# Pool embedding-lookup loop: first block peeled out, slot waits gathered ahead of the per-block index copy

A Trainium2 kernel in raw Bass, reviewed for correctness before it was run.

## The reference

~~~python
import numpy as np
import jax
import jax.numpy as jnp
def _softmax(x, axis=-1):
    return jax.nn.softmax(x, axis=axis)
def _gelu(x):
    return jax.nn.gelu(x, approximate=True)
def _silu(x):
    return jax.nn.silu(x)
def _sigmoid(x):
    return jax.nn.sigmoid(x)
def _layernorm(x, axis=-1, eps=1e-05):
    m = jnp.mean(x, axis=axis, keepdims=True)
    v = jnp.var(x, axis=axis, keepdims=True)
    return (x - m) / jnp.sqrt(v + eps)
def _scatter_add(tgt, idx, src, axis=0):
    return tgt.at[idx].add(src)
def _segment_sum(src, seg, n):
    return jax.ops.segment_sum(src, seg, n)
kernel_name = 'mk_dlrm_tower_d1_rec_r8_01dc1e'
def setup_inputs(seed: int=0):
    np.random.seed(seed)
    _w = jnp.asarray
    def _rec_inputs():
        import jax
        import jax.numpy as jnp
        _tk = jax.random.key(seed)
        dense_ctx = jax.random.normal(jax.random.fold_in(_tk, 190), (1024, 16), jnp.float32)
        ids = jnp.stack([jax.random.randint(jax.random.fold_in(_tk, 200 + f), (1024,), 0, v, jnp.int32) for f, v in enumerate([125000, 1250, 1000, 125000, 125000, 1250, 12500, 1250, 1000, 1000, 1250, 125000, 1250, 12500, 1250, 1250, 1000, 1000, 12500, 125000, 125000, 1250, 125000, 125000, 12500, 125000, 125000, 125000, 12500, 125000, 12500, 1000])], axis=1)
        tbl_0 = 0.05 * jax.random.normal(jax.random.fold_in(_tk, 500 + 0), (125000, 16), jnp.float32)
        tbl_1 = 0.05 * jax.random.normal(jax.random.fold_in(_tk, 500 + 1), (1250, 16), jnp.float32)
        tbl_2 = 0.05 * jax.random.normal(jax.random.fold_in(_tk, 500 + 2), (1000, 16), jnp.float32)
        tbl_3 = 0.05 * jax.random.normal(jax.random.fold_in(_tk, 500 + 3), (125000, 16), jnp.float32)
        tbl_4 = 0.05 * jax.random.normal(jax.random.fold_in(_tk, 500 + 4), (125000, 16), jnp.float32)
        tbl_5 = 0.05 * jax.random.normal(jax.random.fold_in(_tk, 500 + 5), (1250, 16), jnp.float32)
        tbl_6 = 0.05 * jax.random.normal(jax.random.fold_in(_tk, 500 + 6), (12500, 16), jnp.float32)
        tbl_7 = 0.05 * jax.random.normal(jax.random.fold_in(_tk, 500 + 7), (1250, 16), jnp.float32)
        tbl_8 = 0.05 * jax.random.normal(jax.random.fold_in(_tk, 500 + 8), (1000, 16), jnp.float32)
        tbl_9 = 0.05 * jax.random.normal(jax.random.fold_in(_tk, 500 + 9), (1000, 16), jnp.float32)
        tbl_10 = 0.05 * jax.random.normal(jax.random.fold_in(_tk, 500 + 10), (1250, 16), jnp.float32)
        tbl_11 = 0.05 * jax.random.normal(jax.random.fold_in(_tk, 500 + 11), (125000, 16), jnp.float32)
        tbl_12 = 0.05 * jax.random.normal(jax.random.fold_in(_tk, 500 + 12), (1250, 16), jnp.float32)
        tbl_13 = 0.05 * jax.random.normal(jax.random.fold_in(_tk, 500 + 13), (12500, 16), jnp.float32)
        tbl_14 = 0.05 * jax.random.normal(jax.random.fold_in(_tk, 500 + 14), (1250, 16), jnp.float32)
        tbl_15 = 0.05 * jax.random.normal(jax.random.fold_in(_tk, 500 + 15), (1250, 16), jnp.float32)
        tbl_16 = 0.05 * jax.random.normal(jax.random.fold_in(_tk, 500 + 16), (1000, 16), jnp.float32)
        tbl_17 = 0.05 * jax.random.normal(jax.random.fold_in(_tk, 500 + 17), (1000, 16), jnp.float32)
        tbl_18 = 0.05 * jax.random.normal(jax.random.fold_in(_tk, 500 + 18), (12500, 16), jnp.float32)
        tbl_19 = 0.05 * jax.random.normal(jax.random.fold_in(_tk, 500 + 19), (125000, 16), jnp.float32)
        tbl_20 = 0.05 * jax.random.normal(jax.random.fold_in(_tk, 500 + 20), (125000, 16), jnp.float32)
        tbl_21 = 0.05 * jax.random.normal(jax.random.fold_in(_tk, 500 + 21), (1250, 16), jnp.float32)
        tbl_22 = 0.05 * jax.random.normal(jax.random.fold_in(_tk, 500 + 22), (125000, 16), jnp.float32)
        tbl_23 = 0.05 * jax.random.normal(jax.random.fold_in(_tk, 500 + 23), (125000, 16), jnp.float32)
        tbl_24 = 0.05 * jax.random.normal(jax.random.fold_in(_tk, 500 + 24), (12500, 16), jnp.float32)
        tbl_25 = 0.05 * jax.random.normal(jax.random.fold_in(_tk, 500 + 25), (125000, 16), jnp.float32)
        tbl_26 = 0.05 * jax.random.normal(jax.random.fold_in(_tk, 500 + 26), (125000, 16), jnp.float32)
        tbl_27 = 0.05 * jax.random.normal(jax.random.fold_in(_tk, 500 + 27), (125000, 16), jnp.float32)
        tbl_28 = 0.05 * jax.random.normal(jax.random.fold_in(_tk, 500 + 28), (12500, 16), jnp.float32)
        tbl_29 = 0.05 * jax.random.normal(jax.random.fold_in(_tk, 500 + 29), (125000, 16), jnp.float32)
        tbl_30 = 0.05 * jax.random.normal(jax.random.fold_in(_tk, 500 + 30), (12500, 16), jnp.float32)
        tbl_31 = 0.05 * jax.random.normal(jax.random.fold_in(_tk, 500 + 31), (1000, 16), jnp.float32)
        _rk = jax.random.fold_in(_tk, 7)
        W_top1 = 0.0606339 * jax.random.normal(jax.random.fold_in(_tk, 801), (272, 512), jnp.float32)
        W_top2 = 0.0441942 * jax.random.normal(jax.random.fold_in(_tk, 802), (512, 256), jnp.float32)
        W_top3 = 0.0625 * jax.random.normal(jax.random.fold_in(_tk, 803), (256, 1), jnp.float32)
        b_top1 = jnp.zeros((512,), jnp.float32)
        b_top2 = jnp.zeros((256,), jnp.float32)
        return (dense_ctx, ids, tbl_0, tbl_1, tbl_2, tbl_3, tbl_4, tbl_5, tbl_6, tbl_7, tbl_8, tbl_9, tbl_10, tbl_11, tbl_12, tbl_13, tbl_14, tbl_15, tbl_16, tbl_17, tbl_18, tbl_19, tbl_20, tbl_21, tbl_22, tbl_23, tbl_24, tbl_25, tbl_26, tbl_27, tbl_28, tbl_29, tbl_30, tbl_31, W_top1, b_top1, W_top2, b_top2, W_top3)
    dense_ctx, ids, tbl_0, tbl_1, tbl_2, tbl_3, tbl_4, tbl_5, tbl_6, tbl_7, tbl_8, tbl_9, tbl_10, tbl_11, tbl_12, tbl_13, tbl_14, tbl_15, tbl_16, tbl_17, tbl_18, tbl_19, tbl_20, tbl_21, tbl_22, tbl_23, tbl_24, tbl_25, tbl_26, tbl_27, tbl_28, tbl_29, tbl_30, tbl_31, W_top1, b_top1, W_top2, b_top2, W_top3 = _rec_inputs()
    def _L0_rec_setup():
        import jax, jax.numpy as jnp
        import numpy as np
        NUM_FIELDS = 32
        EMBED_DIM = 16
        BATCH = 512
        CROSS_SIZES = [128, 128, 128]
        def _cin_forward(x, Ws, bs):
            x0 = x
            h = x
            xs = []
            n_layers = len(Ws)
            for i in range(n_layers):
                B, F, E = x0.shape
                G = h.shape[1]
                z = (x0[:, :, None, :] * h[:, None, :, :]).reshape(B, F * G, E)
                y = jax.nn.relu(jnp.einsum('oc,bce->boe', Ws[i], z) + bs[i][None, :, None])
                if i != n_layers - 1:
                    half = y.shape[1] // 2
                    x_keep, h = (y[:, :half, :], y[:, half:, :])
                else:
                    x_keep, h = (y, y)
                xs.append(x_keep)
            return jnp.sum(jnp.concatenate(xs, axis=1), axis=2)
        key = jax.random.key(seed)
        ks = jax.random.split(key, 8)
        x = jax.random.normal(ks[0], (BATCH, NUM_FIELDS, EMBED_DIM), dtype=jnp.float32)
        prev = NUM_FIELDS
        inp = {'x': x}
        for i, cs in enumerate(CROSS_SIZES):
            in_ch = NUM_FIELDS * prev
            scale = 1.0 / np.sqrt(in_ch)
            inp[f'W{i}'] = jax.random.uniform(ks[1 + 2 * i], (cs, in_ch), dtype=jnp.float32, minval=-scale, maxval=scale)
            inp[f'b{i}'] = jax.random.uniform(ks[2 + 2 * i], (cs,), dtype=jnp.float32, minval=-scale, maxval=scale)
            prev = cs // 2
        return inp
    _L0_rec_all = _L0_rec_setup()
    _L0_rec_in = {k: v for k, v in _L0_rec_all.items() if k in ('W0', 'b0', 'W1', 'b1', 'W2', 'b2')}
    del _L0_rec_all
    return {'dense_ctx': dense_ctx, 'ids': ids, 'tbl_0': tbl_0, 'tbl_1': tbl_1, 'tbl_2': tbl_2, 'tbl_3': tbl_3, 'tbl_4': tbl_4, 'tbl_5': tbl_5, 'tbl_6': tbl_6, 'tbl_7': tbl_7, 'tbl_8': tbl_8, 'tbl_9': tbl_9, 'tbl_10': tbl_10, 'tbl_11': tbl_11, 'tbl_12': tbl_12, 'tbl_13': tbl_13, 'tbl_14': tbl_14, 'tbl_15': tbl_15, 'tbl_16': tbl_16, 'tbl_17': tbl_17, 'tbl_18': tbl_18, 'tbl_19': tbl_19, 'tbl_20': tbl_20, 'tbl_21': tbl_21, 'tbl_22': tbl_22, 'tbl_23': tbl_23, 'tbl_24': tbl_24, 'tbl_25': tbl_25, 'tbl_26': tbl_26, 'tbl_27': tbl_27, 'tbl_28': tbl_28, 'tbl_29': tbl_29, 'tbl_30': tbl_30, 'tbl_31': tbl_31, 'W_top1': W_top1, 'b_top1': b_top1, 'W_top2': W_top2, 'b_top2': b_top2, 'W_top3': W_top3, 'L0_rec_W0': _L0_rec_in['W0'], 'L0_rec_b0': _L0_rec_in['b0'], 'L0_rec_W1': _L0_rec_in['W1'], 'L0_rec_b1': _L0_rec_in['b1'], 'L0_rec_W2': _L0_rec_in['W2'], 'L0_rec_b2': _L0_rec_in['b2']}
def reference(dense_ctx, ids, tbl_0, tbl_1, tbl_2, tbl_3, tbl_4, tbl_5, tbl_6, tbl_7, tbl_8, tbl_9, tbl_10, tbl_11, tbl_12, tbl_13, tbl_14, tbl_15, tbl_16, tbl_17, tbl_18, tbl_19, tbl_20, tbl_21, tbl_22, tbl_23, tbl_24, tbl_25, tbl_26, tbl_27, tbl_28, tbl_29, tbl_30, tbl_31, W_top1, b_top1, W_top2, b_top2, W_top3, L0_rec_W0, L0_rec_b0, L0_rec_W1, L0_rec_b1, L0_rec_W2, L0_rec_b2):
    import jax
    import jax.numpy as jnp
    def _L0_rec_ref(x, W0, b0, W1, b1, W2, b2):
        import jax, jax.numpy as jnp
        import numpy as np
        NUM_FIELDS = 32
        EMBED_DIM = 16
        BATCH = 512
        CROSS_SIZES = [128, 128, 128]
        def _cin_forward(x, Ws, bs):
            x0 = x
            h = x
            xs = []
            n_layers = len(Ws)
            for i in range(n_layers):
                B, F, E = x0.shape
                G = h.shape[1]
                z = (x0[:, :, None, :] * h[:, None, :, :]).reshape(B, F * G, E)
                y = jax.nn.relu(jnp.einsum('oc,bce->boe', Ws[i], z) + bs[i][None, :, None])
                if i != n_layers - 1:
                    half = y.shape[1] // 2
                    x_keep, h = (y[:, :half, :], y[:, half:, :])
                else:
                    x_keep, h = (y, y)
                xs.append(x_keep)
            return jnp.sum(jnp.concatenate(xs, axis=1), axis=2)
        return _cin_forward(x, [W0, W1, W2], [b0, b1, b2])
    e = jnp.stack([tbl_0[ids[:, 0]], tbl_1[ids[:, 1]], tbl_2[ids[:, 2]], tbl_3[ids[:, 3]], tbl_4[ids[:, 4]], tbl_5[ids[:, 5]], tbl_6[ids[:, 6]], tbl_7[ids[:, 7]], tbl_8[ids[:, 8]], tbl_9[ids[:, 9]], tbl_10[ids[:, 10]], tbl_11[ids[:, 11]], tbl_12[ids[:, 12]], tbl_13[ids[:, 13]], tbl_14[ids[:, 14]], tbl_15[ids[:, 15]], tbl_16[ids[:, 16]], tbl_17[ids[:, 17]], tbl_18[ids[:, 18]], tbl_19[ids[:, 19]], tbl_20[ids[:, 20]], tbl_21[ids[:, 21]], tbl_22[ids[:, 22]], tbl_23[ids[:, 23]], tbl_24[ids[:, 24]], tbl_25[ids[:, 25]], tbl_26[ids[:, 26]], tbl_27[ids[:, 27]], tbl_28[ids[:, 28]], tbl_29[ids[:, 29]], tbl_30[ids[:, 30]], tbl_31[ids[:, 31]]], axis=1)
    z = _L0_rec_ref(e, L0_rec_W0, L0_rec_b0, L0_rec_W1, L0_rec_b1, L0_rec_W2, L0_rec_b2)
    z = z.reshape(z.shape[0], -1)
    h = jnp.concatenate([z, dense_ctx], axis=1)
    h = jnp.maximum(h @ W_top1 + b_top1, 0.0)
    h = jnp.maximum(h @ W_top2 + b_top2, 0.0)
    y = h @ W_top3
    return y
_drawn_inputs = setup_inputs
def setup_inputs(seed=0):
    import zlib
    import numpy as np
    out = dict(_drawn_inputs(seed))
    spreads = {'b_top1': (0.0, 0.356), 'b_top2': (0.0, 0.402)}
    factors = {'tbl_0': 8.0,
     'tbl_1': 8.0,
     'tbl_2': 8.0,
     'tbl_3': 8.0,
     'tbl_4': 8.0,
     'tbl_5': 8.0,
     'tbl_6': 8.0,
     'tbl_7': 8.0,
     'tbl_8': 8.0,
     'tbl_9': 8.0,
     'tbl_10': 8.0,
     'tbl_11': 8.0,
     'tbl_12': 8.0,
     'tbl_13': 8.0,
     'tbl_14': 8.0,
     'tbl_15': 8.0,
     'tbl_16': 8.0,
     'tbl_17': 8.0,
     'tbl_18': 8.0,
     'tbl_19': 8.0,
     'tbl_20': 8.0,
     'tbl_21': 8.0,
     'tbl_22': 8.0,
     'tbl_23': 8.0,
     'tbl_24': 8.0,
     'tbl_25': 8.0,
     'tbl_26': 8.0,
     'tbl_27': 8.0,
     'tbl_28': 8.0,
     'tbl_29': 8.0,
     'tbl_30': 8.0,
     'tbl_31': 8.0,
     'L0_rec_W0': 8.0,
     'L0_rec_W1': 8.0,
     'L0_rec_W2': 8.0,
     'L0_rec_b0': 4.936,
     'L0_rec_b1': 7.234,
     'L0_rec_b2': 7.274}
    for name, (base, spread) in spreads.items():
        noise = np.random.default_rng([zlib.crc32(name.encode()), seed]).standard_normal(out[name].shape)
        drawn = base * np.exp(spread * noise) if base else spread * noise
        out[name] = jnp.asarray(drawn.astype(out[name].dtype))
    for name, factor in factors.items():
        out[name] = (out[name] * factor).astype(out[name].dtype)
    return out
~~~

## The kernel before

This version passed the check below.

~~~python
from contextlib import ExitStack
import concourse.bass as bass
from concourse import mybir
ALU = mybir.AluOpType
ACT = mybir.ActivationFunctionType
F32 = mybir.dt.float32
I32 = mybir.dt.int32
U32 = mybir.dt.uint32
P = 128
FIELDS = 32
EMBED = 16
HALF = 64
QUAD = 4
COLS = QUAD * P
TILES_PER_BLOCK = EMBED // QUAD
GROUP = 4
CHUNKS = FIELDS * HALF // P
GROUPS = CHUNKS // GROUP
RING = 4
XROWS = FIELDS + FIELDS // 2
DENSE = 16
TOP1, TOP2 = 512, 256
def number(t):
    return TILES_PER_BLOCK * t[0] + t[1]
def after(t, n):
    return (t[0], t[1] + n)
def uses_of_parity(t):
    return TILES_PER_BLOCK // 2 * t[0] + t[1] // 2 + 1
PER_SLOT = 2 * GROUPS + 2
def entry0(t):
    first = isinstance(t[0], int) and number(t) == 0
    return 0 if first else PER_SLOT * number(t) - GROUPS
def entry1(t):
    return PER_SLOT * number(t) + 2
def entry2(t, tiles):
    last = isinstance(t[0], int) and number(t) == tiles - 1
    return PER_SLOT * number(t) + 2 * GROUPS - (2 if last else 0)
def ring(entry_of, k, *more):
    return entry_of((0, k), *more) % RING
def dlrm_tower(nc, dense_ctx, ids, tables, w_top1, b_top1, w_top2, b_top2, w_top3,
               w0, b0, w1, b1, w2, b2, xcols, out):
    batch = ids.shape[0]
    BLOCKS = batch // P
    TILES = BLOCKS * TILES_PER_BLOCK
    assert PER_SLOT * TILES_PER_BLOCK % RING == 0 and len(tables) == FIELDS
    with ExitStack() as ctx:
        def sb(name, shape, dt=F32):
            return ctx.enter_context(nc.sbuf_tensor(name, shape, dt))
        def ps(name, shape):
            return ctx.enter_context(nc.psum_tensor(name, shape, F32))
        def sem(name):
            return ctx.enter_context(nc.semaphore(name))
        w0T = sb("w0T", [P, GROUP, P])
        w0T_tail = sb("w0T_tail", [FIELDS, P])
        w1T = sb("w1T", [P, CHUNKS, P])
        w2T = sb("w2T", [P, CHUNKS, P])
        wt1 = sb("wt1", [P, 2, TOP1])
        wt1_dense = sb("wt1_dense", [DENSE, TOP1])
        wt2 = sb("wt2", [P, TOP1 // P, TOP2])
        wt3 = sb("wt3", [P, TOP2 // P])
        ident = sb("ident", [P, P])
        bias0 = sb("bias0", [P, 1])
        bias1 = sb("bias1", [P, 1])
        bias_sum = sb("bias_sum", [P, 2])
        neg_bias = sb("neg_bias", [P, 2])
        bias_all = sb("bias_all", [P, 2])
        bt1 = sb("bt1", [P, TOP1 // P])
        bt2 = sb("bt2", [P, TOP2 // P])
        ids_sb = sb("ids_sb", [P, BLOCKS, FIELDS], I32)
        ids_now = sb("ids_now", [P, FIELDS], I32)
        looked_up = sb("looked_up", [P, FIELDS, EMBED])
        emb = sb("emb", [P, EMBED, GROUP, FIELDS])
        xrows = sb("xrows", [XROWS, COLS])
        shifted = sb("shifted", [P, GROUP, COLS])
        shifted_tail = sb("shifted_tail", [FIELDS, COLS])
        spread = [sb(f"spread{p}", [P, CHUNKS, COLS]) for p in range(2)]
        prod = [sb(f"prod{r}", [P, GROUP, COLS]) for r in range(RING)]
        acc_kept = sb("acc_kept", [P, COLS])
        acc_last = sb("acc_last", [P, COLS])
        fold_kept = sb("fold_kept", [P, COLS // 2])
        fold_last = sb("fold_last", [P, COLS // 2])
        z_kept = sb("z_kept", [P, batch])
        z_last = sb("z_last", [P, batch])
        denseT = sb("denseT", [DENSE, batch])
        y0 = ps("y0", [P, COLS])
        y1 = ps("y1", [P, COLS])
        y2 = ps("y2", [P, COLS])
        h0 = ps("h0", [P, COLS])
        h1 = ps("h1", [P, COLS])
        xT = ps("xT", [P, COLS])
        prep = [ps(f"prep{n}", [P, GROUP, P]) for n in range(2)]
        s_ids = sem("s_ids")
        s_w0 = sem("s_w0")
        s_w1 = sem("s_w1")
        s_w2 = sem("s_w2")
        s_dense = sem("s_dense")
        s_biases = sem("s_biases")
        s_top_w = sem("s_top_w")
        s_ones = sem("s_ones")
        s_ident = sem("s_ident")
        s_neg = sem("s_neg")
        s_sym = sem("s_sym")
        s_turned = sem("s_turned")
        s_stored = sem("s_stored")
        s_now = sem("s_now")
        s_block = sem("s_block")
        s_looked = sem("s_looked")
        s_emb = sem("s_emb")
        s_xT = sem("s_xT")
        s_xrows = sem("s_xrows")
        s_xcols = sem("s_xcols")
        s_shifted = sem("s_shifted")
        s_spread = [[sem(f"s_spread{p}{g}") for g in range(GROUPS)] for p in range(2)]
        s_made = sem("s_made")
        s_used = sem("s_used")
        s_h0 = sem("s_h0")
        s_h1 = sem("s_h1")
        s_sum0 = sem("s_sum0")
        s_sum1 = sem("s_sum1")
        s_sum2 = sem("s_sum2")
        s_fold = sem("s_fold")
        s_z = sem("s_z")
        s_top = sem("s_top")
        s_relu = sem("s_relu")
        s_row = sem("s_row")
        s_out = sem("s_out")
        w0_raw = prod[0][:, 0:2, :].rearrange("p a b -> p (a b)")
        w0_wide = prod[1][:, :, :].rearrange("p a b -> p (a b)")
        w0_dist = spread[1][:, 0:2, :].rearrange("p a b -> p (a b)")
        w1_raw = prod[2][:, :, :].rearrange("p a b -> p (a b)")
        w2_raw = prod[3][:, :, :].rearrange("p a b -> p (a b)")
        dense_raw = spread[0][:, 0, 0:BLOCKS * DENSE]
        hidden1 = spread[0]
        hidden2 = spread[1]
        y_row = sb("y_row", [1, batch])
        PREP_GROUPS = 2 + 2 * GROUPS + 2
        block = ctx.enter_context(nc.Block())
        @block.sync
        def _(sp):
            sp.dma_start(ids_sb[:, :, :], ids.rearrange("(n p) f -> p n f", p=P)).then_inc(s_ids, 16)
            sp.dma_start(w0_raw, w0[:, :]).then_inc(s_w0, 16)
            sp.dma_start(w1_raw[0:HALF, :], w1[HALF:P, :]).then_inc(s_w1, 16)
            sp.dma_start(w1_raw[HALF:P, :], w1[0:HALF, :]).then_inc(s_w1, 16)
            sp.dma_start(w2_raw, w2[:, :]).then_inc(s_w2, 16)
            sp.dma_start(dense_raw.rearrange("p (n c) -> p n c", c=DENSE),
                         dense_ctx.rearrange("(n p) c -> p n c", p=P)).then_inc(s_dense, 16)
            for to, of in ((bias0[HALF:P, :], b0[HALF:P]), (bias1[0:HALF, :], b1[HALF:P]),
                           (bias_all[0:HALF, 0:1], b0[0:HALF]), (bias_all[HALF:P, 0:1], b1[0:HALF]),
                           (bias_all[:, 1:2], b2)):
                sp.dma_start(to, of.rearrange("(p a) -> p a", a=1)).then_inc(s_biases, 16)
            def load_factors(t):
                sp.wait_ge(s_xrows, number(t) + 1)
                sp.dma_start(xcols[number(t)], xrows[:, :]).then_inc(s_xcols, 16)
                sp.wait_ge(s_xcols, 16 * (number(t) + 1))
                x = xcols[number(t)]
                if not (isinstance(t[0], int) and number(t) == 0):
                    sp.wait_ge(s_made, entry0(after(t, -1)) + 2)
                for j in range(GROUP):
                    sp.dma_start(shifted[FIELDS * j:FIELDS * (j + 1), :, :],
                                 bass.AP(x.tensor, x.offset + j * COLS,
                                         [[COLS, FIELDS], [GROUP * COLS, GROUP], [1, COLS]])
                                 ).then_inc(s_shifted, 16)
                sp.dma_start(shifted_tail[:, :], x[FIELDS // 2:XROWS, :]).then_inc(s_shifted, 16)
                k = t[1]
                for g in range(GROUPS):
                    if not (isinstance(t[0], int) and number(t) < 2):
                        sp.wait_ge(s_made, entry2(after(t, -2), TILES) + g + 1)
                    for half in range(2):
                        sp.dma_start(spread[k % 2][HALF * half:HALF * (half + 1), GROUP * g:GROUP * (g + 1), :],
                                     bass.AP(x.tensor, x.offset + (2 * GROUP * g + half) * COLS,
                                             [[0, HALF], [2 * COLS, GROUP], [1, COLS]])
                                     ).then_inc(s_spread[k % 2][g], 16)
            sp.wait_ge(s_stored, PREP_GROUPS)
            load_factors((0, 0))
            load_factors((0, 1))
            sp.dma_start(wt1[:, :, :], w_top1[0:2 * P, :].rearrange("(c p) n -> p c n", p=P)).then_inc(s_top_w, 16)
            sp.dma_start(wt1_dense[:, :], w_top1[2 * P:2 * P + DENSE, :]).then_inc(s_top_w, 16)
            sp.dma_start(wt2[:, :, :], w_top2.rearrange("(c p) n -> p c n", p=P)).then_inc(s_top_w, 16)
            sp.dma_start(wt3[:, :], w_top3.rearrange("(c p) n -> p (c n)", p=P), allow_slow_non_contiguous=True).then_inc(s_top_w, 16)
            sp.dma_start(bt1[:, :], b_top1.rearrange("(c p) -> p c", p=P), allow_slow_non_contiguous=True).then_inc(s_top_w, 16)
            sp.dma_start(bt2[:, :], b_top2.rearrange("(c p) -> p c", p=P), allow_slow_non_contiguous=True).then_inc(s_top_w, 16)
            with sp.Fori(0, BLOCKS - 1) as i:
                for k in range(1, 1 + TILES_PER_BLOCK):
                    load_factors((i, k + 1))
            for k in range(1, TILES_PER_BLOCK - 1):
                load_factors((BLOCKS - 1, k + 1))
            for n in range(2):
                sp.wait_ge(s_row, n + 1)
                sp.dma_start(out.rearrange("b a -> a b")[:, TOP1 * n:TOP1 * (n + 1)],
                             y_row[:, TOP1 * n:TOP1 * (n + 1)]).then_inc(s_out, 16)
            sp.wait_ge(s_out, 32)
        @block.gpsimd
        def _(pool):
            pool.memset(ident[:, :], 0.0).then_inc(s_ones, 1)
            pool.wait_ge(s_ones, 1)
            pool.affine_select(out=ident[:, :], in_=ident[:, :], compare_op=ALU.not_equal, fill=1.0,
                               base=0, pattern=[[-1, P]], channel_multiplier=1).then_inc(s_ident, 1)
            pool.wait_ge(s_ids, 16)
            with pool.Fori(0, BLOCKS) as i:
                pool.wait_ge(s_looked, 16 * FIELDS * i)
                pool.tensor_copy(ids_now[:, :], ids_sb[:, bass.ds(i, 1), :]).then_inc(s_now, 1)
                pool.wait_ge(s_emb, i)
                pool.wait_ge(s_now, i + 1)
                pool.sem_inc(s_block, 1)
                for f in range(FIELDS):
                    pool.indirect_dma_start(
                        out=looked_up[:, f, :], out_offset=None, in_=tables[f][:, :],
                        in_offset=bass.IndirectOffsetOnAxis(ap=ids_now[:, f:f + 1].bitcast(U32), axis=0),
                    ).then_inc(s_looked, 16)
        @block.tensor
        def _(pe):
            def turn(n, chunks, rows, source):
                if n >= 2:
                    pe.wait_ge(s_stored, n - 1)
                for c in range(chunks):
                    last = pe.transpose(prep[n % 2][0:rows, c, :], source(c), ident[:, :])
                last.then_inc(s_turned, 1)
            pe.wait_ge(s_ident, 1)
            pe.wait_ge(s_sym, 6)
            turn(0, GROUP, P, lambda c: w0_dist[:, P * c:P * (c + 1)])
            turn(1, 1, FIELDS, lambda c: w0_dist[:, P * GROUP:P * GROUP + FIELDS])
            pe.wait_ge(s_w1, 32)
            for g in range(GROUPS):
                turn(2 + g, GROUP, P, lambda c: w1_raw[:, P * (GROUP * g + c):P * (GROUP * g + c + 1)])
            pe.wait_ge(s_w2, 16)
            for g in range(GROUPS):
                turn(2 + GROUPS + g, GROUP, P, lambda c: w2_raw[:, P * (GROUP * g + c):P * (GROUP * g + c + 1)])
            pe.wait_ge(s_dense, 16)
            for g in range(2):
                turn(2 + 2 * GROUPS + g, GROUP, DENSE,
                     lambda c: dense_raw[:, DENSE * (GROUP * g + c):DENSE * (GROUP * g + c + 1)])
            pe.wait_ge(s_stored, PREP_GROUPS)
            def turn_x(t):
                q = t[1] % TILES_PER_BLOCK
                if q == 0:
                    pe.wait_ge(s_emb, t[0] + t[1] // TILES_PER_BLOCK + 1)
                if not (isinstance(t[0], int) and number(t) == 0):
                    pe.wait_ge(s_xrows, number(t))
                    pe.wait_ge(s_made, entry0(after(t, -1)) + 2)
                for e in range(QUAD):
                    last = pe.transpose(xT[:, P * e:P * (e + 1)],
                                        emb[:, QUAD * q + e, :, :].rearrange("p a f -> p (a f)"), ident[:, :])
                last.then_inc(s_xT, 1)
            def layer0(t):
                pe.wait_ge(s_h0, number(t))
                pe.wait_ge(s_sum0, number(t))
                e, r = entry0(t), ring(entry0, t[1])
                pe.wait_ge(s_made, e + 1)
                for c in range(GROUP):
                    last = pe.matmul(y0[:, :], w0T[:, c, :], prod[r][:, c, :], start=(c == 0), stop=False)
                last.then_inc(s_used, 1)
                pe.wait_ge(s_made, e + 2)
                pe.matmul(y0[:, :], w0T_tail[:, :], prod[(r + 1) % RING][0:FIELDS, 0, :],
                          start=False, stop=True).then_inc(s_used, 1)
            def big_layer(y, w, e, r, between=None):
                for g in range(GROUPS):
                    pe.wait_ge(s_made, e + g + 1)
                    for c in range(GROUP):
                        last = pe.matmul(y[:, :], w[:, GROUP * g + c, :], prod[(r + g) % RING][:, c, :],
                                         start=(g == 0 and c == 0), stop=(g == GROUPS - 1 and c == GROUP - 1))
                    last.then_inc(s_used, 1)
                    if g == 0 and between:
                        between()
            def layer1(t):
                pe.wait_ge(s_h1, number(t))
                pe.wait_ge(s_sum1, number(t))
                big_layer(y1, w1T, entry1(t), ring(entry1, t[1]))
            def layer2(t, between=None):
                pe.wait_ge(s_sum2, number(t))
                big_layer(y2, w2T, entry2(t, TILES),
                          entry2(t, TILES) % RING if isinstance(t[0], int) else ring(entry2, t[1], TILES),
                          between)
            def slot(s):
                layer2(after(s, -1), lambda: turn_x(after(s, 1)))
                layer1(s)
                layer0(after(s, 1))
            turn_x((0, 0))
            layer0((0, 0))
            turn_x((0, 1))
            layer1((0, 0))
            layer0((0, 1))
            with pe.Fori(0, BLOCKS - 1) as i:
                for k in range(1, 1 + TILES_PER_BLOCK):
                    slot((i, k))
            for k in range(1, TILES_PER_BLOCK - 1):
                slot((BLOCKS - 1, k))
            last_tile = (BLOCKS - 1, TILES_PER_BLOCK - 1)
            layer2(after(last_tile, -1))
            layer1(last_tile)
            layer2(last_tile)
            banks = [y0, y1, h0, h1, xT, y2]
            pe.wait_ge(s_z, 2 * BLOCKS)
            pe.wait_ge(s_top_w, 6 * 16)
            step = 0
            for n in range(2):
                rows = slice(TOP1 * n, TOP1 * (n + 1))
                for m in range(TOP1 // P):
                    if step >= len(banks):
                        pe.wait_ge(s_relu, step - len(banks) + 1)
                    bank = banks[step % len(banks)]
                    cols = slice(P * m, P * (m + 1))
                    pe.matmul(bank[:, :], wt1[:, 0, cols], z_kept[:, rows], start=True, stop=False)
                    pe.matmul(bank[:, :], wt1[:, 1, cols], z_last[:, rows], start=False, stop=False)
                    pe.matmul(bank[:, :], wt1_dense[:, cols], denseT[:, rows],
                              start=False, stop=True).then_inc(s_top, 1)
                    step += 1
            for n in range(2):
                pe.wait_ge(s_relu, TOP1 // P * (n + 1))
                for m in range(TOP2 // P):
                    pe.wait_ge(s_relu, step - len(banks) + 1)
                    bank = banks[step % len(banks)]
                    for c in range(TOP1 // P):
                        last = pe.matmul(bank[:, :], wt2[:, c, P * m:P * (m + 1)],
                                         hidden1[:, TOP1 // P * n + c, :], start=(c == 0), stop=(c == TOP1 // P - 1))
                    last.then_inc(s_top, 1)
                    step += 1
            for n in range(2):
                pe.wait_ge(s_relu, 2 * TOP1 // P + TOP2 // P * (n + 1))
                for c in range(TOP2 // P):
                    last = pe.matmul(prep[n].rearrange("p a b -> p (a b)")[0:1, :], wt3[:, c:c + 1],
                                     hidden2[:, TOP2 // P * n + c, :], start=(c == 0), stop=(c == TOP2 // P - 1))
                last.then_inc(s_top, 1)
        @block.scalar
        def _(act):
            act.wait_ge(s_biases, 5 * 16)
            def take_rows(t):
                b = t[0] + t[1] // TILES_PER_BLOCK
                act.wait_ge(s_looked, 16 * FIELDS * (b + 1))
                act.wait_ge(s_xT, number(t))
                act.copy(emb[:, :, :, :], looked_up.rearrange("p f e -> p e f").unsqueeze(2).to_broadcast(
                    [P, EMBED, GROUP, FIELDS])).then_inc(s_emb, 1)
            def take_x(t):
                act.wait_ge(s_xT, number(t) + 1)
                act.wait_ge(s_xcols, 16 * number(t))
                act.copy(xrows[:, :], xT[0:XROWS, :]).then_inc(s_xrows, 1)
            def go_on(h, y, half, bias, s_h):
                lanes = slice(half * HALF, half * HALF + HALF)
                for to in (slice(0, HALF), slice(HALF, P)):
                    last = act.activation(h[to, :], y[lanes, :], ACT.Relu, bias=bias[lanes, :])
                last.then_inc(s_h, 1)
            def slot(s):
                nxt = after(s, 1)
                if nxt[1] % TILES_PER_BLOCK == 0:
                    take_rows(nxt)
                take_x(nxt)
                act.wait_ge(s_used, entry1(s) + GROUPS)
                go_on(h1, y1, 0, bias1, s_h1)
                act.wait_ge(s_used, entry0(nxt) + 2)
                go_on(h0, y0, 1, bias0, s_h0)
            take_rows((0, 0))
            take_x((0, 0))
            act.wait_ge(s_used, 2)
            go_on(h0, y0, 1, bias0, s_h0)
            slot((0, 0))
            with act.Fori(0, BLOCKS - 1) as i:
                for k in range(1, 1 + TILES_PER_BLOCK):
                    slot((i, k))
            for k in range(1, TILES_PER_BLOCK - 1):
                slot((BLOCKS - 1, k))
            last_tile = (BLOCKS - 1, TILES_PER_BLOCK - 1)
            act.wait_ge(s_used, entry1(last_tile) + GROUPS)
            go_on(h1, y1, 0, bias1, s_h1)
            banks = [y0, y1, h0, h1, xT, y2]
            act.wait_ge(s_top_w, 6 * 16)
            step = 0
            for n in range(2):
                for m in range(TOP1 // P):
                    act.wait_ge(s_top, step + 1)
                    act.activation(hidden1[:, TOP1 // P * n + m, :], banks[step % len(banks)][:, :], ACT.Relu,
                                   bias=bt1[:, m:m + 1]).then_inc(s_relu, 1)
                    step += 1
            for n in range(2):
                for m in range(TOP2 // P):
                    act.wait_ge(s_top, step + 1)
                    act.activation(hidden2[:, TOP2 // P * n + m, :], banks[step % len(banks)][:, :], ACT.Relu,
                                   bias=bt2[:, m:m + 1]).then_inc(s_relu, 1)
                    step += 1
            for n in range(2):
                act.wait_ge(s_top, step + 1)
                act.copy(y_row[:, TOP1 * n:TOP1 * (n + 1)],
                         prep[n].rearrange("p a b -> p (a b)")[0:1, :]).then_inc(s_row, 1)
                step += 1
        @block.vector
        def _(dve):
            wide = w0_wide.rearrange("p (f g) -> p f g", g=2 * FIELDS)
            raw = w0_raw.rearrange("p (f g) -> p f g", g=FIELDS)
            dve.wait_ge(s_w0, 16)
            for n in range(2):
                dve.tensor_tensor(wide[:, :, FIELDS * n:FIELDS * (n + 1)], raw, raw.rearrange("p f g -> p g f"),
                                  ALU.add).then_inc(s_sym, 1)
            dve.wait_ge(s_sym, 2)
            def diagonal(ap, width, start, count):
                return bass.AP(ap.tensor, ap.offset + start, [list(ap.ap[0]), [width + 1, count]])
            H = FIELDS // 2
            dve.tensor_copy(w0_dist[:, FIELDS:FIELDS * H].rearrange("p (d f) -> p d f", f=FIELDS),
                            bass.AP(w0_wide.tensor, w0_wide.offset + 1,
                                    [list(w0_wide.ap[0]), [1, H - 1], [2 * FIELDS + 1, FIELDS]])).then_inc(s_sym, 1)
            dve.tensor_copy(w0_dist[:, 0:FIELDS], diagonal(w0_raw, FIELDS, 0, FIELDS)).then_inc(s_sym, 1)
            dve.tensor_copy(w0_dist[:, FIELDS * H:FIELDS * H + H],
                            diagonal(w0_raw, FIELDS, H, H)).then_inc(s_sym, 1)
            dve.tensor_copy(w0_dist[:, FIELDS * H + H:FIELDS * (H + 1)],
                            diagonal(w0_raw, FIELDS, H * FIELDS, H)).then_inc(s_sym, 1)
            homes = [w0T[:, :, :], w0T_tail[:, :]]
            homes += [w1T[:, GROUP * g:GROUP * (g + 1), :] for g in range(GROUPS)]
            homes += [w2T[:, GROUP * g:GROUP * (g + 1), :] for g in range(GROUPS)]
            homes += [denseT[:, TOP1 * g:TOP1 * (g + 1)] for g in range(2)]
            for n, home in enumerate(homes):
                dve.wait_ge(s_turned, n + 1)
                if n == 1:
                    source = prep[1][0:FIELDS, 0, :]
                elif n >= 2 + 2 * GROUPS:
                    source = prep[n % 2][0:DENSE, :, :].rearrange("p a b -> p (a b)")
                else:
                    source = prep[n % 2][:, :, :]
                dve.tensor_copy(home, source).then_inc(s_stored, 1)
            dve.wait_ge(s_biases, 5 * 16)
            dve.tensor_scalar(neg_bias[:, :], bias_all[:, :], -1.0, None, ALU.mult).then_inc(s_neg, 1)
            dve.tensor_scalar(bias_sum[:, :], bias_all[:, :], float(EMBED), None, ALU.mult).then_inc(s_neg, 1)
            dve.wait_ge(s_neg, 2)
            dve.wait_ge(s_stored, PREP_GROUPS)
            def multiply(e, r, chunks, a, b, lanes=P):
                if not isinstance(e, int) or e >= RING:
                    dve.wait_ge(s_used, e - RING + 1)
                dve.tensor_tensor(prod[r % RING][0:lanes, 0:chunks, :], a,
                                  b.unsqueeze(1).to_broadcast([lanes, chunks, COLS]), ALU.mult).then_inc(s_made, 1)
            def add_up(acc, y, lanes, col, t, s_sum):
                if t[1] % TILES_PER_BLOCK == 0:
                    dve.tensor_scalar(acc[lanes, :], y[lanes, :], neg_bias[lanes, col:col + 1], None,
                                      ALU.max).then_inc(s_sum, 1)
                else:
                    dve.wait_ge(s_sum, number(t))
                    dve.scalar_tensor_tensor(out=acc[lanes, :], in0=y[lanes, :],
                                             scalar=neg_bias[lanes, col:col + 1], in1=acc[lanes, :],
                                             op0=ALU.max, op1=ALU.add).then_inc(s_sum, 1)
            def fold(acc, half, z, col, t, s_sum):
                b = t[0] + t[1] // TILES_PER_BLOCK
                dve.wait_ge(s_sum, number(t) + 1)
                dve.tensor_tensor(half[:, :], acc[:, 0:COLS // 2], acc[:, COLS // 2:COLS],
                                  ALU.add).then_inc(s_fold, 1)
                dve.wait_ge(s_fold, 2 * b + col + 1)
                dve.scalar_tensor_tensor(out=z[:, bass.ds(P * b, P)], in0=half[:, 0:P],
                                         scalar=bias_sum[:, col:col + 1], in1=half[:, P:2 * P],
                                         op0=ALU.add, op1=ALU.add).then_inc(s_z, 1)
            KEPT0, KEPT1, ALL = slice(0, HALF), slice(HALF, P), slice(0, P)
            def sum0(t):
                dve.wait_ge(s_used, entry0(t) + 2)
                add_up(acc_kept, y0, KEPT0, 0, t, s_sum0)
            def sum1(t):
                dve.wait_ge(s_used, entry1(t) + GROUPS)
                add_up(acc_kept, y1, KEPT1, 0, t, s_sum1)
                if t[1] % TILES_PER_BLOCK == TILES_PER_BLOCK - 1:
                    dve.wait_ge(s_sum0, number(t) + 1)
                    fold(acc_kept, fold_kept, z_kept, 0, t, s_sum1)
            def sum2(t):
                dve.wait_ge(s_used, entry2(t, TILES) + GROUPS)
                add_up(acc_last, y2, ALL, 1, t, s_sum2)
                if t[1] % TILES_PER_BLOCK == TILES_PER_BLOCK - 1:
                    fold(acc_last, fold_last, z_last, 1, t, s_sum2)
            def group(buffer, g):
                return buffer[:, GROUP * g:GROUP * (g + 1), :]
            def layer0(t):
                dve.wait_ge(s_shifted, 16 * (GROUP + 1) * (number(t) + 1))
                dve.wait_ge(s_xT, number(t) + 1)
                e, r = entry0(t), ring(entry0, t[1])
                multiply(e, r, GROUP, shifted[:, :, :], xT[:, :])
                multiply(e + 1, r + 1, 1, shifted_tail[:, :].unsqueeze(1), xT[0:FIELDS, :], FIELDS)
            def layer1(t):
                dve.wait_ge(s_h0, number(t) + 1)
                e, r, p = entry1(t), ring(entry1, t[1]), t[1] % 2
                for g in range(GROUPS):
                    dve.wait_ge(s_spread[p][g], 32 * uses_of_parity(t))
                    multiply(e + g, r + g, GROUP, group(spread[p], g), h0[:, :])
            def layer2(t, between=None):
                dve.wait_ge(s_h1, number(t) + 1)
                e = entry2(t, TILES)
                r = e % RING if isinstance(t[0], int) else ring(entry2, t[1], TILES)
                for g in range(GROUPS):
                    multiply(e + g, r + g, GROUP, group(spread[t[1] % 2], g), h1[:, :])
                    if g == 1:
                        sum1(t)
            def slot(s):
                layer2(after(s, -1))
                sum0(s)
                layer1(s)
                layer0(after(s, 1))
                sum2(after(s, -1))
            layer0((0, 0))
            sum0((0, 0))
            layer1((0, 0))
            layer0((0, 1))
            with dve.Fori(0, BLOCKS - 1) as i:
                for k in range(1, 1 + TILES_PER_BLOCK):
                    slot((i, k))
            for k in range(1, TILES_PER_BLOCK - 1):
                slot((BLOCKS - 1, k))
            last_tile = (BLOCKS - 1, TILES_PER_BLOCK - 1)
            layer2(after(last_tile, -1))
            sum0(last_tile)
            layer1(last_tile)
            sum2(after(last_tile, -1))
            layer2(last_tile)
            sum2(last_tile)
TABLES = FIELDS
def kernel(**inputs):
    import numpy as np
    import concourse.bacc as bacc
    from concourse.bass_utils import run_bass_kernel_spmd
    nc = bacc.Bacc("TRN2", target_bir_lowering=False, num_devices=1)
    arrays = {}
    def dram(name):
        a = np.ascontiguousarray(inputs[name])
        arrays["in_" + name] = a
        return nc.dram_tensor("in_" + name, a.shape, mybir.dt.from_np(a.dtype), kind="ExternalInput").ap()
    batch = inputs["ids"].shape[0]
    tiles = batch // P * TILES_PER_BLOCK
    tables = [dram(f"tbl_{f}") for f in range(TABLES)]
    xcols = nc.dram_tensor("xcols", (tiles, XROWS, COLS), F32, kind="Internal").ap()
    out = nc.dram_tensor("out", (batch, 1), F32, kind="ExternalOutput").ap()
    dlrm_tower(nc, dram("dense_ctx"), dram("ids"), tables, dram("W_top1"), dram("b_top1"),
               dram("W_top2"), dram("b_top2"), dram("W_top3"), dram("L0_rec_W0"), dram("L0_rec_b0"),
               dram("L0_rec_W1"), dram("L0_rec_b1"), dram("L0_rec_W2"), dram("L0_rec_b2"), xcols, out)
    result = run_bass_kernel_spmd(nc, [arrays], core_ids=[0])
    return result.results[0]["out"]
~~~

## The change

The GpSimd stream that gathers embedding rows is restructured around a helper `look_up(b)`, which copies one block's ids into `ids_now` and issues the 32 indirect DMAs. Block 0 needs no earlier block to have drained, so it is issued straight after `s_ids`. Blocks 1 to 7 run in a loop that first waits until the previous block's gathers have landed and `looked_up` has been consumed. The aim is the same sequence of lookups without the trivially true waits of the first trip.

~~~diff
--- before.py
+++ after.py
@@ -195,19 +195,22 @@
             pool.wait_ge(s_ones, 1)
             pool.affine_select(out=ident[:, :], in_=ident[:, :], compare_op=ALU.not_equal, fill=1.0,
                                base=0, pattern=[[-1, P]], channel_multiplier=1).then_inc(s_ident, 1)
             pool.wait_ge(s_ids, 16)
-            with pool.Fori(0, BLOCKS) as i:
-                pool.wait_ge(s_looked, 16 * FIELDS * i)
-                pool.tensor_copy(ids_now[:, :], ids_sb[:, bass.ds(i, 1), :]).then_inc(s_now, 1)
-                pool.wait_ge(s_emb, i)
-                pool.wait_ge(s_now, i + 1)
+            def look_up(b):
+                pool.tensor_copy(ids_now[:, :], ids_sb[:, bass.ds(b, 1), :]).then_inc(s_now, 1)
+                pool.wait_ge(s_now, b + 1)
                 pool.sem_inc(s_block, 1)
                 for f in range(FIELDS):
                     pool.indirect_dma_start(
                         out=looked_up[:, f, :], out_offset=None, in_=tables[f][:, :],
                         in_offset=bass.IndirectOffsetOnAxis(ap=ids_now[:, f:f + 1].bitcast(U32), axis=0),
                     ).then_inc(s_looked, 16)
+            look_up(0)
+            with pool.Fori(1, BLOCKS) as b:
+                pool.wait_ge(s_looked, 16 * FIELDS * b)
+                pool.wait_ge(s_emb, b)
+                look_up(b)
         @block.tensor
         def _(pe):
             def turn(n, chunks, rows, source):
                 if n >= 2:
~~~

## The check

The check is the build for the chip, then a run in the instruction-level simulator with its race detector on. The run must end, and the outputs must be finite and agree with the reference within bounds. The ways it can end:

A. it passes
B. a data race: two accesses to the same memory (SBUF, PSUM or DRAM) that nothing orders, a PSUM bank conflict among them
C. a semaphore race: a wait that different increments can meet, or an increment or clear that is not ordered with a wait and can change what the wait sees
D. deadlock or hang: instructions wait on each other for ever, whether the build finds the cycle, the simulator stops, or the run times out
E. NaN or inf turns up in an output or on the way
F. wrong values: finite, but they differ from the reference by more than the check allows
G. a read of memory that was never written or still holds another tile's data, or an access out of bounds
H. the build refuses the kernel: no space, an operand or instruction that the hardware rules do not allow, or a check of the builder such as low-precision accumulation
I. the chip stops the program with an error

## The review, before the run

Only the Pool stream changes. With batch 1024, `BLOCKS` is 8 and each block issues 32 gathers of +16, so `s_looked` gains 512 per block.

**`looked_up`.** The gathers write it, and ScalarE reads it in `take_rows`, which waits for 512·(b+1) and then increments `s_emb`. Before block b's gathers, Pool runs `pool.wait_ge(s_emb, b)`, which the copy of block b−1 satisfies. That wait now sits before the index copy instead of after it. The gathers still follow it in program order. They also follow `pool.wait_ge(s_now, b + 1)`, which needs the copy that itself came after both waits. Even if a wait is attached to the `tensor_copy`, the order therefore reaches the DMAs.

**`ids_now`.** Pool writes it, and the gathers read it as their offsets. The overwrite in trip b follows `pool.wait_ge(s_looked, 16 * FIELDS * b)`. That value is exactly the total of blocks 0 to b−1, so all earlier gathers are complete. For b=1 the wait is 512, supplied by the peeled call's 32 DMAs. Write before read is ordered by `s_now`.

**Block 0.** `look_up(0)` skips the waits on `s_looked` and `s_emb`, both of which were "at least 0" before. `pool.wait_ge(s_ids, 16)` still precedes it, so `ids_sb` is loaded.

**Counts.** The peeled call plus `Fori(1, BLOCKS)` makes 1 + 7 = 8 blocks, provided the second argument is an end rather than a count.
- `s_now` reaches 8, and each wait b+1 is met by copy b alone.
- `s_looked` ends at 4096, which is ScalarE's last wait.
- Pool's last wait on `s_emb` is 7, and ScalarE supplies 8.
- `s_block` is incremented 8 times and never awaited, as before.

**Semaphore ambiguity.** ScalarE's wait for 512·(b+1) cannot be met by the next block's gathers, because those wait for `s_emb` ≥ b+1, which ScalarE raises only after its own wait. Pool's wait on `s_looked` has no later gather in flight. `s_emb` cannot run ahead of Pool either, because `take_rows(b)` needs block b's gathers.

**Deadlock.** Pool trip b needs `take_rows(b-1)`. That needs the gathers of block b−1 and `s_xT` ≥ 4(b−1), which TensorE supplies from earlier blocks. No edge returns to trip b. Moving the `s_emb` wait earlier only delays an index copy that nobody outside Pool awaits, so it costs a little prefetch at most.

**Indices and shapes.** `ids_sb[:, bass.ds(b, 1), :]` is now also taken with a constant 0. `bass.ds` with a Python integer is already used in the passing version: `fold` at the last tile calls `z[:, bass.ds(P * b, P)]` with b = 7. The [P, 1, FIELDS] source into a [P, FIELDS] destination was accepted with a register start. In the loop b runs from 1 to 7, inside the tensor.

**DMA resources.** At most 32 gathers are in flight, since each trip drains the last. That is the same as before, although the program text now holds 64 of them.

**Numerics and the rest.** Ids stay int32 copies below 2^24, and the same rows land in the same places. No PSUM bank, product-ring slot or DRAM buffer changes its accesses. Later arrival of rows only stretches ScalarE's existing wait.

The place that deserves the least trust is the builder's treatment of the peeled call: a constant `bass.ds(0, 1)` on a middle dimension, and a `Fori` that starts at 1. No other loop here starts above 0. Neither gives a concrete reason to fail.

Chances: A 90%, B 2%, C 2%, D 1%, E 0.5%, F 1%, G 0.5%, H 2.5%, I 0.5%.

Forecast: A.

## The result

The version passed the check.

## Which parts matter

Each of these was run through the same check:

- the change without its part at lines 210 to 210 (from `@block.tensor`) of the kernel before: deadlocked ("DeadlockException: Deadlock detected! / simulate(): machine quiescent with 13 timeline(s) still parked — deadlock: /   core 0 I-1183: parked on SemWait { wait: SyncWait { sync_type: semaphore, id: 115, ant_name: Some("s_looked"), wait_mode: sem_ge_imm, wait_value: Some(512), wait_reg: None }, receive_overhead_ns: 4 }")

## Why

The passing run decides the result. The run with a part left out settles less, and what follows keeps the two apart.

**The calls of `look_up`.** The part left out is the text inserted just before `@block.tensor`: `look_up(0)` and the `Fori(1, BLOCKS)` loop. Without it the helper is defined and never called.
- `s_looked` is incremented only by the gathers inside `look_up`, so its value stays 0.
- In code order ScalarE waits on `s_biases`, then enters `take_rows((0, 0))`, which runs `act.wait_ge(s_looked, 16 * FIELDS * (b + 1))`, that is 512. The message shows an immediate wait on `s_looked` for 512, which fits that line.
- No instruction holds ScalarE up in a cycle. The producer is absent, and engines that need `s_emb`, `s_xT` or `s_xrows` stall behind it.

The run shows that without these calls the wait for the first rows is never met; by the code they are the only source of rows. It does not test the two waits inside the loop one by one.

**The trip count.** `look_up(0)` plus b = 1 to 7 gives 8 blocks. At 32 gathers of 16 each, `s_looked` ends at 4096, the value of ScalarE's last wait. The pass shows that `Fori(1, BLOCKS)` takes an end rather than a count, or at least that blocks 1 to 7 are covered, since the outputs agree. Keeping `Fori(0, BLOCKS)` after the peeled call would have issued block 0 twice and put the counts one block ahead of the data (not run).

**`looked_up`.** Trip b overwrites rows that ScalarE reads for block b−1. `pool.wait_ge(s_emb, b)` comes first, and `s_emb` reaches b only when the `act.copy` of block b−1 completes. Without this line the gathers of block 1 could land while block 0 is still being copied (not run).

**`ids_now`.** The gathers of block b−1 take their offsets from it, and the copy of trip b overwrites it.
- `pool.wait_ge(s_looked, 16 * FIELDS * b)` requires the full total of all earlier gathers, so no partial count can meet it.
- In the new order `s_emb` ≥ b also implies this total, because ScalarE raised it after waiting for 512·b itself. In the old code the copy stood ahead of the `s_emb` wait, so the `s_looked` wait alone protected it. By this reading the `s_looked` wait is now redundant; that was not run.

**Index copy to gather.** `pool.wait_ge(s_now, b + 1)` stands between `tensor_copy` and the first gather. The Trainium skill's "GPSIMD Engine Reference" says consecutive Pool instructions are no barrier between the eight cores, so program order on Pool would not replace it.

**Block 0.** The dropped waits were for 0 and always true. `pool.wait_ge(s_ids, 16)` still comes first, so `ids_sb` is loaded. The constant `bass.ds(0, 1)` was accepted, as the pass shows.

The evidence does not settle whether the new shape is faster. The index copy of block b now waits for ScalarE to consume block b−1, where it could run earlier before.

## On a chip

The Trainium skill's "Debugging Trainium Hangs" lists too many descriptors for the Pool queue's SBUF carveout as a cause of hangs, and nothing shown says whether the simulator models that limit. By the code, at most 32 gathers are outstanding at once, as before the change, so the change adds no new exposure there.

## The review in hindsight

The review was right. The deciding step was the count of producers against consumers: "The peeled call plus `Fori(1, BLOCKS)` makes 1 + 7 = 8 blocks", with `s_looked` ending at 4096, joined to the point that the gathers still follow both waits in program order. The run without the calls shows that the consumers depend on these producers, since a wait for 512 on `s_looked` is then never met; it does not test the totals.

It named a start of 1 in `Fori` and a constant `bass.ds(0, 1)` as the least trusted places, and marked the end-or-count question as a condition. The text could not close that question fully; the pass shows at least that blocks 1 to 7 are covered.

One thing could have been added. The review gave the `s_looked` wait as the guard of `ids_now`. It did not notice that with the `s_emb` wait now ahead of the copy, that guard follows from `s_emb` as well, through ScalarE's own wait for 512·b. This does not affect the forecast.

## What to carry to other kernels

When the first trip of a loop is peeled into a helper call, check that the dropped waits were for values true from the start, such as 0, and that the peeled call plus the new loop bounds produce exactly the totals that consumers on other engines wait for. A helper that alone raises a semaphore and is never called leaves the waits on that semaphore for values above 0 parked for ever, and the first place to look is the earliest fixed-value wait on the semaphore that only the helper raises. When a wait moves across a copy, list again which wait protects each buffer, because the guard can change.
